# A change to a kernel

A Trainium2 kernel in raw Bass for eight cores. Each change is traced through the code before it is run; then its result is given, and at the end why.

## The inputs

From the reference program:

~~~python
kernel_name = 'mk_seq_postln_d2_jaxref_1024_3e9da8'
~~~

The reference program's inputs, by name, type and shape, before any split over the cores:

~~~text
L0_attn_x: float32 [8, 2048, 1024]
L0_attn_Wq: float32 [1024, 1024]
L0_attn_Wk: float32 [1024, 1024]
L0_attn_Wv: float32 [1024, 1024]
L0_attn_Wo: float32 [1024, 1024]
L0_attn_bo: float32 [1024]
L0_ffn_w_router: float32 [1024]
L0_ffn_W1: float32 [1024, 4096]
L0_ffn_b1: float32 [4096]
L0_ffn_W2: float32 [4096, 1024]
L0_ffn_b2: float32 [1024]
L1_attn_time_decay: float32 [1024]
L1_attn_time_first: float32 [1024]
L1_attn_time_mix_k: float32 [1024]
L1_attn_time_mix_v: float32 [1024]
L1_attn_time_mix_r: float32 [1024]
L1_attn_Wk: float32 [1024, 1024]
L1_attn_Wv: float32 [1024, 1024]
L1_attn_Wr: float32 [1024, 1024]
L1_attn_Wo: float32 [1024, 1024]
L1_ffn_w_r: float32 [1024, 1]
L1_ffn_b_r: float32 [1]
L1_ffn_W1: float32 [1024, 4096]
L1_ffn_b1: float32 [4096]
L1_ffn_W2: float32 [4096, 1024]
L1_ffn_b2: float32 [1024]
~~~

## The kernel

This version passes the check below. Parts that the changes do not touch are left out, as marked.

~~~python
import math
from contextlib import ExitStack
import numpy as np
import itertools
import ml_dtypes
import concourse.bass as bass
import concourse.mybir as mybir
from concourse.bass_utils import run_bass_kernel_spmd
F32 = mybir.dt.float32
BF16 = mybir.dt.bfloat16
AF = mybir.ActivationFunctionType
ALU = mybir.AluOpType
AX = mybir.AxisListType
D = 1024
T = 2048
NC = 8
# ... lines 17 to 20 left out
NTT = 4
BF = ml_dtypes.bfloat16
EPS = 1e-5
NT = T // 128
NSEL = T // 2
NS = NSEL // 128
ROW = D + 4
NX = 5
NMX = 4
NXT = 3
TABLES = 329
def _slopes16():
    s = 2.0 ** (-0.5)
    return [s ** (i + 1) for i in range(16)]
SEMAPHORES = (
    "cp_in const_set id_in rt_in bo_in "
    "xb0_in xb1_in xb2_in xb3_in tri_in bsp_in ev_in "
# ... lines 38 to 51 stand in the diff
        return self[name]
class Mem:
    pass
class Tally:
    def __init__(self, sem, n):
        self.sem, self.n = sem, n
    def inc(self, instruction):
        instruction.then_inc(self.sem, 1)
        self.n += 1
        return self.n
class Kern:
# ... lines 63 to 70 left out
    def dram_in(self, name, shape, dtype=F32):
        self.din[name] = self.nc.dram_tensor(name, shape, dtype, kind="ExternalInput").ap()
        return self.din[name]
    def sb(self, name, shape, dtype=F32, es=None):
        return (es or self.es).enter_context(self.nc.sbuf_tensor(name, shape, dtype))
    def allocate(self):
        nc, sb = self.nc, self.sb
# ... lines 78 to 83 left out
        self.trid = self.dram_in("tri", [128, 128], BF16)
        self.bspd = self.dram_in("biasp", [128, 2 * STEEP * 16])
        self.evd = self.dram_in("keyscale", [128, 16 * H])
        self.w1d = [self.dram_in(f"W1g{i}", [NC, 128, 4 * 1024]) for i in range(2)]
        self.w2d = [self.dram_in(f"W2g{i}", [NC, 128, 4 * 1024]) for i in range(2)]
        self.ktd = self.dram_in("KTh", [128, NC * 1024])
        self.vtd = self.dram_in("VTh", [128, NC * 1024])
        self.rtd = self.dram_in("RTh", [128, NC * 1024])
        self.otd = self.dram_in("OTh", [128, NC * 1024])
        self.xrd = self.dram_in("xrows", [T, D])
        self.bod = self.dram_in("bo_row", [1, D])
# ... lines 95 to 102 stand in the diff
        self.CP = sb("CP", [128, 145])
        self.EPSC = sb("EPSC", [128, 2])
        self.ONE = sb("ONE", [128, 1], BF16)
        self.IDF = sb("IDF", [128, 128])
        self.SL = [self.es.enter_context(nc.psum_tensor(f"SL{i}", [128, 1024], F32))[:] for i in range(2)]
        self.P = [self.SL[i // 2][:, (i % 2) * 512:(i % 2) * 512 + 512] for i in range(4)]
        self.CX = self.es.enter_context(nc.psum_tensor("CX", [128, 1024], F32))[:]
        self.P += [self.CX[:, 0:512], self.CX[:, 512:1024]]
        with ExitStack() as a:
            self.TP = [a.enter_context(nc.psum_tensor(f"TP{i}", [128, 1024], BF16))[:] for i in range(2)]
        self.P += [self.es.enter_context(nc.psum_tensor(f"P{i}", [128, 512], F32))[:] for i in range(6, 8)]
        self.PAIR = [self.SL[0], self.SL[1], self.CX]
# ... lines 115 to 120 left out
            self.ROWS = sb("ROWS", [128, NT * ROW], F32, a)[:].rearrange("p (t d) -> p t d", d=ROW)
        with ExitStack() as a:
            self.W2A = sb("W2A", [128, FC * D], BF16, a)[:]
        self.R = Mem()
# ... lines 125 to 137 left out
            m.BG = sb("BG", [128, D], F32, a)[:]
# ... lines 139 to 148 left out
            self.ROUTE.WR = sb("WR", [128, D], F32, a)[:]
        with ExitStack() as a:
# ... lines 151 to 160 left out
            qk = [sb(f"QK{i}", [128, 2 * T], BF16, a) for i in range(2)]
            self.QT = [q[:, 0:T] for q in qk]
            self.KT = [q[:, T:2 * T] for q in qk]
            self.WO = [self.WQK[:], qk[0][:]]
            self.CTX = [sb(f"CTX{c}", [128, T], BF16, a) for c in range(4)]
            with ExitStack() as b:
                self.WV = [sb(f"WV{i}", [128, 4096], BF16, b)[:] for i in range(2)]
# ... lines 168 to 174 stand in the diff
            m.JQ = sb("JQ", [128, D], BF16, a)[:]
            m.JE = sb("JE", [128, 128], BF16, a)[:]
            m.SUM = sb("stSUM", [128, NT], F32, a)[:]
            m.ZW = sb("stZW", [128, NT], F32, a)[:]
            m.SSQ = sb("stSSQ", [128, NT], F32, a)[:]
            m.M = sb("stM", [128, NT], F32, a)[:]
# ... lines 181 to 194 stand in the diff
            m.TH = sb("stTH", [128, 1], F32, a)[:]
            self.RTAB = sb("RTAB", [128, TABLES], F32, a)
            m.RK = sb("RK", [128, NT], F32, a)[:]
            m.LO = sb("LO", [128, NT], F32, a)[:]
            m.HI = sb("HI", [128, NT], F32, a)[:]
            m.GE = sb("HOTGE", [128, NT * (NS + 1)], F32, a)[:].rearrange("p (t i) -> p t i", i=NS + 1)
            m.HOTB = sb("HOTB", [128, NT * NS], F32, a)[:].rearrange("p (t i) -> p t i", i=NS)
            m.HOTV = sb("HOTV", [128, NT * 3 * NS], BF16, a)[:].rearrange("p (t j i) -> p t j i", j=3, i=NS)
            m.HOTA = sb("HOTA", [128, NT * 128], BF16, a)[:].rearrange("p (t q) -> p t q", q=128)
        with ExitStack() as a:
# ... lines 205 to 211 stand in the diff
            m.ID = sb("ID", [128, NS], mybir.dt.int32, a)[:]
# ... lines 213 to 219 stand in the diff
            m.EE = [sb(f"EE{i}", [128, 1024], F32, a)[:].rearrange("p (i t) -> p i t", i=2) for i in range(3)]
            m.ER = [sb(f"ER{i}", [128, 512], F32, a)[:] for i in range(2)]
            m.MX = [sb(f"MX{i}", [128, 512], F32, a)[:] for i in range(NMX)]
# ... lines 223 to 234 left out
            m.RWK = sb("RWK", [128, NC * T], BF16, a)[:]
# ... lines 236 to 241 left out
    order = []
# ... lines 243 to 251 left out
PROJECTIONS = _projection_order()
# ... lines 253 to 258 left out
def filled(n):
# ... lines 260 to 270 left out
    first = 8 * group_qk(hp + 1, 0, 0)
# ... lines 272 to 274 left out
def attn_tensor(e, k):
    s, P = k.s, k.P
    e.wait_ge(s.const_set, 3)
    def project(i):
# ... lines 279 to 282 left out
        if PROJECTIONS[g][0] == "qk":
            _, hp, tt, which = PROJECTIONS[g]
# ... lines 285 to 289 left out
            mm = e.matmul(out, k.WQK[:, w0:w0 + 128], k.XB[c][:, tt * 512:tt * 512 + 512],
                          start=(c == 0), stop=(c == NC - 1))
        else:
            _, tile, half = PROJECTIONS[g]
            if tile == 0 and c == 0:
                e.wait_ge(s.wv0_in if half == 0 else s.wv1_in, 16)
            mm = e.matmul(out, k.XB[c][:, tile * 128:(tile + 1) * 128],
# ... lines 297 to 299 left out
    def score(hp, qt, kt):
# ... lines 301 to 309 left out
        for i in range(2):
            mm = e.matmul(sl[:, i * 512 + lo:(i + 1) * 512], k.KT[hp % 2][64 * i:64 * i + 64, kt * 128:(kt + 1) * 128],
                          k.QT[hp % 2][64 * i:64 * i + 64, qt * 512 + lo:qt * 512 + 512], start=True, stop=True)
        mm.then_inc(s.s_mm, 1)
    def context(hp, qt, kt):
# ... lines 315 to 323 left out
        for i in range(2):
# ... lines 325 to 327 left out
            mm = e.matmul(P[4 + i][:, lo:512], k.VT[hp // 4][:, v0:v0 + 128],
# ... lines 329 to 331 left out
    order = [(hp, qt, kt) for hp in range(H // 2) for qt in range(NTT) for kt in range(4 * qt + 4)]
# ... lines 333 to 387 left out
def attn_vector(e, k):
    s, P = k.s, k.P
    e.wait_ge(s.ev_in, 16)
    def evict(g):
        e.wait_ge(s.g_mm, g + 1)
        if PROJECTIONS[g][0] == "qk":
            _, hp, tt, which = PROJECTIONS[g]
            dst = k.QT[hp % 2] if which == 0 else k.KT[hp % 2]
            e.tensor_copy(dst[:, tt * 512:tt * 512 + 512], P[6 + g % 2]).then_inc(s.g_ev, 1)
        else:
            _, tile, half = PROJECTIONS[g]
# ... lines 399 to 441 left out
def attn_gpsimd(e, k):
    s = k.s
    def load_x(tt):
        e.dma_start(out=k.XBA[:].rearrange("p (c t) -> p c t", t=T)[:, :, tt * 512:(tt + 1) * 512],
                    in_=k.xT.rearrange("c p t -> p c t")[:, :, tt * 512:(tt + 1) * 512]
                    ).then_inc(s[f"xb{tt}_in"], 16)
    def load_qk(hp):
        w0 = (hp % 2) * 2048
        sem = s.wqk0_in if hp % 2 == 0 else s.wqk1_in
        e.dma_start(out=k.WQK[:, w0:w0 + 1024], in_=k.wqd[hp]).then_inc(sem, 16)
        e.dma_start(out=k.WQK[:, w0 + 1024:w0 + 2048], in_=k.wkd[hp]).then_inc(sem, 16)
# ... lines 453 to 460 left out
    def add_bias(tiles):
        for t in tiles:
            e.tensor_tensor(k.ROWS[:, t, 0:D], k.ROWS[:, t, 0:D], k.BO, ALU.add).then_inc(s.x_bias, 1)
# ... lines 464 to 479 left out
    for g in range(4):
        e.dma_start(out=k.W1A[g], in_=k.w1d[0][g]).then_inc(s[f"w1_{g}_in"], 16)
    e.wait_ge(s.xr3_in, 16)
    add_bias(range(6, 8))
def attn_sync(e, k):
    s = k.s
    rows = k.xrd.rearrange("(t p) d -> p t d", p=128)
    e.wait_ge(s.ctx_mm, STEPS)
    e.dma_start(out=k.ROWS[:, 0:6, 0:D], in_=rows[:, 0:6, :]).then_inc(s.xr0_in, 16)
    e.wait_ge(s.ctx_mm, 4 * STEPS)
    e.dma_start(out=k.ROWS[:, 8:12, 0:D], in_=rows[:, 8:12, :]).then_inc(s.xr1_in, 16)
    e.dma_start(out=k.ROWS[:, 12:16, 0:D], in_=rows[:, 12:16, :]).then_inc(s.xr2_in, 16)
    e.wait_ge(s.normed, 2 * (H // 2) * NTT)
# ... lines 493 to 498 stand in the diff
    if n == 0:
        e.wait_ge(s.normed, 2 * (H // 2) * NTT - 2)
        e.wait_ge(s.cx_out, (H // 2) * NTT)
    else:
        e.wait_ge(s.ek, 4 * NC)
        e.wait_ge(s.ekv, 4 * NC)
        e.wait_ge(s.er, 4 * NC)
    e.wait_ge(s.wo0_in, 16 * (n + 1))
    e.wait_ge(s.wo1_in, 16 * (n + 1))
    e.wait_ge(s.id_in, 16)
    for it in range(NT + 5):
        t = it
# ... lines 511 to 522 stand in the diff
                                  out[:, c * 512:c * 512 + 512], start=(c == 0), stop=(c == NC - 1))
            mm.then_inc(s.rw_mm, 1)
        t = it - 3
        if 0 <= t < NT:
            e.wait_ge(s.score, w + t + 1)
            if t >= 1:
                e.wait_ge(s.row_ev, w + t)
            e.transpose(k.P[6][:, 0:128], m.SC[:, t:t + 1].to_broadcast([128, 128]),
                        k.IDF[:]).then_inc(s.row_mm, 1)
        t = it - 5
        if 1 <= t < NT:
            e.wait_ge(s.cmp_done, w + t + 1)
            if t >= 2:
                e.wait_ge(s.g_sum, (NT - 1) * n + t - 1)
            for u in range(t):
                mm = e.matmul(k.P[7][:, u:u + 1], m.CMP[t % 2][:, 128 * u:128 * u + 128],
                              k.ONE[:], start=True, stop=True)
            mm.then_inc(s.col_mm, 1)
    e.wait_ge(s.row_ev, w + NT)
    if n == 1:
        e.wait_ge(s.rank, 6)
        e.transpose(k.P[6][:, 0:128], m.TC.to_broadcast([128, 128]), k.IDF[:]).then_inc(s.th_mm, 1)
    e.wait_ge(s.rk_done, n + 1)
    for t in range(NT):
        if t % 4 == 0:
# ... lines 548 to 576 stand in the diff
            if n == 1 and t == 0:
# ... lines 578 to 597 stand in the diff
    st = Tally(s.st, 2 * w)
    rk = Tally(s.rank, 2 * n)
    e.wait_ge(s.wr_in, 16 * (n + 1))
    e.memset(m.GS, 0.0)
    e.tensor_reduce(m.SW, m.WR, axis=AX.X, op=ALU.add).then_inc(s.wr_sum, 1)
    e.wait_ge(s.wr_sum, n + 1)
    for it in range(NT + 6):
# ... lines 605 to 617 stand in the diff
            c = slice(t, t + 1)
            e.wait_ge(s.r_exp, w + t + 1)
            e.tensor_tensor(m.B[:, c], m.M[:, c], m.R[:, c], ALU.mult)
            e.scalar_tensor_tensor(m.W[:, c], m.V[:, c], m.R[:, c], m.R[:, c], ALU.mult, ALU.mult).then_inc(s.st_w, 1)
            e.wait_ge(s.st, 2 * (w + t) + 2)
            if n == 0:
                e.tensor_tensor(m.SC[:, c], m.U[:, c], m.R[:, c], ALU.mult).then_inc(s.score, 1)
            else:
                e.tensor_scalar(m.SC[:, c], m.U[:, c], m.R[:, c], k.CP[:, 144:145],
                                ALU.mult, ALU.add).then_inc(s.score, 1)
        t = it
        if t < NT:
# ... lines 630 to 636 stand in the diff
            e.scalar_tensor_tensor(m.V[:, c], m.SUM[:, c], m.M[:, c], m.SSQ[:, c],
                                   ALU.mult, ALU.add).then_inc(s.st_v, 1)
            e.wait_ge(s.z_w, w + t + 1)
            st.inc(e.scalar_tensor_tensor(m.U[:, c], m.M[:, c], m.SW, m.ZW[:, c], ALU.mult, ALU.add))
        t = it - 4
        if 0 <= t < NT:
            if t == 0:
                e.wait_ge(s.rt_in, 16 * (n + 1))
            e.wait_ge(s.row_ev, w + t + 1)
            if t >= 3:
                e.wait_ge(s.col_mm, (NT - 1) * n + t - 2)
            e.tensor_scalar(m.CMP[t % 2][:, 0:128 * t + 128], m.SROW[:, 0:128 * t + 128], m.SC[:, t:t + 1], None,
                            ALU.is_ge, ALU.add, accum_out=m.CGE[:, t:t + 1])
            if t >= 1:
                e.wait_ge(s.cmp_done, w + t)
            e.scalar_tensor_tensor(m.JE, m.SROW[:, 128 * t:128 * t + 128], m.SC[:, t:t + 1], k.RTAB[:, 0:128],
                                   ALU.is_equal, ALU.mult, accum_out=m.EQ[:, t:t + 1]).then_inc(s.cmp_done, 1)
        t = it - 5
        if 1 <= t < NT:
            e.wait_ge(s.col_mm, (NT - 1) * n + t)
            if t >= 2:
                e.wait_ge(s.g_sum, (NT - 1) * n + t - 1)
            e.tensor_tensor(m.GS[:, 0:t], m.GS[:, 0:t], k.P[7][:, 0:t], ALU.add).then_inc(s.g_sum, 1)
    e.wait_ge(s.cmp_done, w + NT)
    c1 = rk.inc(e.tensor_tensor(m.CGE, m.CGE, m.EQ, ALU.subtract))
    e.wait_ge(s.rank, c1)
    c2 = rk.inc(e.tensor_tensor(m.CGE, m.CGE, k.RTAB[:, 128:144], ALU.add))
    e.wait_ge(s.rank, c2)
    e.wait_ge(s.g_sum, (NT - 1) * (n + 1))
    if n == 0:
        e.tensor_tensor(m.RK, m.CGE, m.GS, ALU.subtract).then_inc(s.rk_done, 1)
# ... lines 668 to 674 stand in the diff
        c6 = rk.inc(e.tensor_scalar(m.E1, m.SC, m.TH, None, ALU.is_gt))
        e.wait_ge(s.rank, c6)
        c7 = rk.inc(e.scalar_tensor_tensor(m.E1, m.E1, -2.0 * T, m.CGE, ALU.mult, ALU.add))
        e.wait_ge(s.rank, c7)
        e.tensor_scalar(m.RK, m.E1, 2.0 * T, None, ALU.add).then_inc(s.rk_done, 1)
def slot_tokens(e, k, n):
    s, m, g = k.s, k.ROUTE, k.G
    tab = k.RTAB
    e.wait_ge(s.rk_done, n + 1)
    hv = Tally(s.hot_v, 4 * n)
    v = hv.inc(e.tensor_tensor(m.GE, m.RK.unsqueeze(2).to_broadcast([128, NT, NS + 1]),
                               tab[:, 272:281].unsqueeze(1).to_broadcast([128, NT, NS + 1]), ALU.is_ge))
    e.wait_ge(s.hot_v, v)
    v = hv.inc(e.tensor_reduce(m.HI, m.GE[:, :, 1:NS + 1], axis=AX.X, op=ALU.add))
    b = hv.inc(e.tensor_tensor(m.HOTB, m.GE[:, :, 0:NS], m.GE[:, :, 1:NS + 1], ALU.subtract))
    e.wait_ge(s.hot_v, v)
    v = hv.inc(e.scalar_tensor_tensor(m.LO, m.HI, -128.0, m.RK, ALU.mult, ALU.add))
    e.wait_ge(s.hot_v, b)
# ... lines 693 to 695 left out
    e.wait_ge(s.hot_v, v)
    for b in range(4):
        q = slice(4 * b, 4 * b + 4)
        e.tensor_tensor(m.HOTA[:, q], m.LO[:, q].unsqueeze(2).to_broadcast([128, 4, 128]),
                        tab[:, 144:272].unsqueeze(1).to_broadcast([128, 4, 128]), ALU.is_equal).then_inc(s.hot_a, 1)
    e.wait_ge(s.hot_mm, n + 1)
    ids = k.P[6][:, 256:256 + 3 * NS].rearrange("p (j i) -> p j i", j=3)
    e.tensor_scalar(g.OCC, ids[:, 2], -2.0 * T, 2.0 * T, ALU.mult, ALU.add).then_inc(s.slot_id, 1)
    e.tensor_copy(g.NUM, ids[:, 0]).then_inc(s.slot_id, 1)
    e.wait_ge(s.slot_id, 4 * n + 2)
# ... lines 706 to 746 stand in the diff
        e.wait_ge(s.up_mm, FC * n + 4 * (i + 1))
        e.dma_start(out=k.W1A[i], in_=k.w1d[n][4 + i]).then_inc(s[f"w1_{i}_in"], 16)
        load_w2(2 + i)
    load_w2(6)
    load_w2(7)
    if n == 0:
        e.wait_ge(s.up_mm, FC)
        load_kvr(e, k, 0)
# ... lines 755 to 763 stand in the diff
        if i + NX < NS:
            e.wait_ge(s.sl_p, NS * n + i + 1)
            gather(NS + NX + i)
def xs_load(k, n, j):
    at = 2 * NS * n + j
    return k.G.XS[at % NX], k.s[f"xs{at % NX}_in"], 16 * (at // NX + 1)
def slots_sync(e, k, n):
    s = k.s
    e.wait_ge(s.score, NT * (n + 1))
    e.dma_start(out=k.G.B2, in_=k.b2d[n].to_broadcast([128, D])).then_inc(s.b2_in, 16)
def slots_tensor(e, k, n):
    s, m = k.s, k.G
    w = NS * n
    def turn(i):
# ... lines 778 to 784 stand in the diff
            mm = e.transpose(k.TP[i % 2][:, c * 128:(c + 1) * 128], m.XS16[i % 2][:, c * 128:(c + 1) * 128], k.IDB[:])
        mm.then_inc(s.tp_mm, 1)
    def up(f, half):
        g, q = f // 4, f % 4
        for c in range(NC):
            mm = e.matmul(k.PAIR[f % 3][:, half * 512:half * 512 + 512],
                          k.W1A[g % 4][:, q * 1024 + c * 128:q * 1024 + c * 128 + 128],
                          m.XST[:, c * NSEL + half * 512:c * NSEL + half * 512 + 512],
                          start=(c == 0), stop=(c == NC - 1))
        return mm
    for i in range(4):
        turn(i)
    e.wait_ge(s.tp_ev, w + 4)
    e.wait_ge(s.z_add, NT * (n + 1))
    e.wait_ge(s.w1_0_in, 16 * (2 * n + 1))
# ... lines 800 to 805 left out
    e.wait_ge(s.tp_ev, w + NS)
    for f in range(3):
        up(f, 1).then_inc(s.up_mm, 1)
    for f in range(3, FC):
        if f % 4 == 0:
            e.wait_ge(s[f"w1_{f // 4 % 4}_in"], 16 * (2 * n + f // 16 + 1))
        e.wait_ge(s.gelu, FC * n + f - 2)
        for c in range(NC):
            for half in range(2):
                mm = e.matmul(k.PAIR[f % 3][:, half * 512:half * 512 + 512],
# ... lines 816 to 818 left out
        mm.then_inc(s.up_mm, 1)
    e.wait_ge(s.gelu, FC * (n + 1))
    for i in range(NS):
        if i >= 3:
            e.wait_ge(s.sl_z, w + i - 2)
        for f in range(FC):
            if i == 0 and f % 4 == 0:
                e.wait_ge(s[f"w2_{f // 4}_in"], 16 * (n + 1))
            for half in range(2):
                mm = e.matmul(k.PAIR[i % 3][:, half * 512:half * 512 + 512],
# ... lines 829 to 831 left out
        mm.then_inc(s.dn_mm, 1)
def slots_vector(e, k, n):
# ... lines 834 to 836 left out
    def transposed(i):
        e.wait_ge(s.tp_mm, w + i + 1)
        e.tensor_copy(xst[:, :, 128 * i:128 * i + 128],
# ... lines 840 to 856 stand in the diff
        e.wait_ge(s.gate_d, 1)
        e.reciprocal(g.GATE, g.SSC).then_inc(s.gate, 1)
        e.wait_ge(s.gate, 1)
    e.wait_ge(s.up_mm, FC * (n + 1))
    def prepare(i):
        x, sem, count = xs_load(k, n, NS + i)
        e.wait_ge(sem, count)
        if i >= 2:
            e.wait_ge(s.sl_out, w + i - 1)
        if i == 0:
            e.wait_ge(s.b2_in, 16 * (n + 1))
# ... lines 868 to 878 stand in the diff
            prepare(i + 1)
        st, xp = m.ST[i % 2], m.XP[i % 2]
        e.wait_ge(s.dn_mm, w + i + 1)
        e.wait_ge(s.sl_p, w + i + 1)
        e.scalar_tensor_tensor(xp, k.PAIR[i % 3], g.GATE[:, i:i + 1] if n == 0 else 1.0, xp, ALU.mult, ALU.add,
                               accum_out=st[:, 1:2]).then_inc(s.sl_z, 1)
        e.wait_ge(s.sl_z, w + i + 1)
        e.tensor_scalar(st[:, 2:3], st[:, 1:2], 1.0 / D, None, ALU.mult).then_inc(s.sl_st, 1)
        e.wait_ge(s.sl_st, 2 * (w + i) + 1)
        e.tensor_tensor(st[:, 3:4], st[:, 2:3], st[:, 2:3], ALU.mult).then_inc(s.sl_st, 1)
        e.wait_ge(s.sl_st, 2 * (w + i) + 2)
        e.wait_ge(s.sl_sq, w + i + 1)
        e.scalar_tensor_tensor(st[:, 5:6], st[:, 4:5], 1.0 / D, st[:, 3:4], ALU.mult, ALU.subtract).then_inc(s.sl_v, 1)
        e.wait_ge(s.sl_r, w + i + 1)
        e.scalar_tensor_tensor(st[:, 8:9], st[:, 2:3], -1.0, st[:, 7:8], ALU.mult, ALU.mult).then_inc(s.sl_c, 1)
def slots_scalar(e, k, n):
# ... lines 895 to 904 stand in the diff
        e.activation(g.H[:, f * NSEL:(f + 1) * NSEL], k.PAIR[f % 3], act,
                     bias=k.CP[:, b1 + f:b1 + f + 1], scale=1.0).then_inc(s.gelu, 1)
    for i in range(NS):
        st, xp = m.ST[i % 2], m.XP[i % 2]
        e.wait_ge(s.sl_z, w + i + 1)
        e.activation(m.JS, xp, AF.Square, accum_out=st[:, 4:5]).then_inc(s.sl_sq, 1)
        e.wait_ge(s.sl_v, w + i + 1)
        e.activation(st[:, 6:7], st[:, 5:6], AF.Ln, bias=k.EPSC[:, 0:1]).then_inc(s.sl_ln, 1)
        e.wait_ge(s.sl_ln, w + i + 1)
        e.activation(st[:, 7:8], st[:, 6:7], AF.Exp, scale=-0.5).then_inc(s.sl_r, 1)
        e.wait_ge(s.sl_c, w + i + 1)
        if i >= 2 or n == 1:
            e.wait_ge(s.back0 if i % 2 == 0 else s.back1, 16 * (4 * n + i // 2))
        e.activation(m.OUT[i % 2], xp, AF.Identity, scale=st[:, 7:8], bias=st[:, 8:9]).then_inc(s.sl_out, 1)
NU = NTT * NC
def mix_sync(e, k):
    s, m = k.s, k.R
    e.wait_ge(s.back0, 16 * NS // 2)
    e.wait_ge(s.back1, 16 * NS // 2)
    e.dma_start(out=k.ROUTE.WR, in_=k.wrd[1].to_broadcast([128, D])).then_inc(s.wr_in, 16)
    rows = k.X2.rearrange("(t p) d -> t p d", p=128)
    for t in range(NT):
# ... lines 927 to 947 stand in the diff
                    in_=w[:, c * 1024:(c + 1) * 1024]).then_inc(k.s[f"kvr{c}_in"], 16)
def mix_gpsimd(e, k):
    s, m = k.s, k.R
# ... lines 951 to 954 left out
    def gated(u0, u1):
        for u in range(u0, u1):
            blk, c = u // NC, u % NC
            e.wait_ge(s.rcp, u + 1)
            ee = m.EE[u % 3]
            at = c * T + blk * 512
            e.tensor_tensor(m.RWK[:, at:at + 512], ee[:, 0, :], ee[:, 1, :], ALU.mult).then_inc(s.rwk, 1)
    gated(0, NU - 6)
    e.wait_ge(s.pr_mm, 3 * (NU - 4))
    e.dma_start(out=m.OT[0].rearrange("p (c m) -> p c m", m=512), in_=ot[:, :, 0]).then_inc(s.wo0_in, 16)
    gated(NU - 6, NU - 5)
    e.wait_ge(s.pr_mm, 3 * (NU - 3))
# ... lines 967 to 969 left out
def mix_tensor(e, k):
    s, m, P = k.s, k.R, k.P
    e.wait_ge(s.sl_z, NS)
    free = (s.ek, s.ekv, s.er)
    def turn(j):
        blk, c = j // NC, j % NC
        if c == 0:
            e.wait_ge(s[f"xr{blk}_in"], 16 + 64)
        if j >= 2:
            e.wait_ge(s.xt_ev, j - 1)
        for i in range(4):
            mm = e.transpose(P[4 + j % 2][:, 128 * i:128 * i + 128],
                             m.X2R[(4 * blk + i) % 8][:, c * 128:(c + 1) * 128], k.IDF[:])
        mm.then_inc(s.tt_mm, 1)
    for j in range(AHEAD + 1):
        turn(j)
    for u in range(NU):
        blk, c = u // NC, u % NC
        if blk == 0:
            e.wait_ge(s[f"kvr{c}_in"], 48)
        for i in range(3):
            if u >= 2:
                e.wait_ge(free[i], u - 1)
            for kc in range(NC):
                if c == 0:
                    e.wait_ge(s.lerp, 3 * (blk * NC + kc) + i + 1)
                mm = e.matmul(P[(0, 2, 6)[i] + u % 2], m.KVR[c][:, i * 1024 + kc * 128:i * 1024 + kc * 128 + 128],
                              m.XK[blk % 2][:, i, kc, :], start=(kc == 0), stop=(kc == NC - 1))
            mm.then_inc(s.pr_mm, 1)
        if u + AHEAD + 1 < NU:
            turn(u + AHEAD + 1)
def mix_scalar(e, k):
    s, m, P = k.s, k.R, k.P
    e.wait_ge(s.dn_mm, NS)
    e.activation(m.DEC, k.CP[:, 56:64], AF.Exp).then_inc(s.dec_a, 1)
    e.activation(m.EU, k.CP[:, 64:72], AF.Exp).then_inc(s.dec_a, 1)
    e.wait_ge(s.dec_a, 1)
    e.activation(m.DCOL, m.DEC, AF.Exp, scale=-1.0).then_inc(s.dec_a, 1)
    def scaled(j):
# ... lines 1009 to 1020 left out
        for i in range(3):
# ... lines 1022 to 1024 left out
            e.activation(m.MX[q % NMX], xt[:, 1:513], AF.Identity,
                         scale=k.CP[:, 72 + 8 * i + c:73 + 8 * i + c]).then_inc(s.mx_done, 1)
# ... lines 1027 to 1041 left out
        e.activation(x, x, AF.Exp, scale=-1.0).then_inc(s.rcp, 1)
# ... lines 1043 to 1064 left out
def mix_vector(e, k):
    s, m, P = k.s, k.R, k.P
# ... lines 1067 to 1091 left out
    def chain(u):
# ... lines 1093 to 1104 left out
        e.wait_ge(s.er, u + 1)
        e.wait_ge(s.chain, c2)
        e.scalar_tensor_tensor(ee[:, 1, :], m.ER[u % 2], 1.0, ee[:, 1, :], ALU.add, ALU.mult).then_inc(s.den, 1)
# ... lines 1108 to 1130 left out
def vector_program(e, k):
    s = k.s
    e.memset(k.EPSC[:, 0:1], EPS).then_inc(s.const_set, 1)
    e.memset(k.EPSC[:, 1:2], EPS / 4).then_inc(s.const_set, 1)
# ... lines 1135 to 1150 left out
def sync_program(e, k):
# ... lines 1152 to 1156 left out
    e.dma_start(out=k.BO, in_=k.bod.to_broadcast([128, D])).then_inc(s.bo_in, 16)
    e.dma_start(out=k.CP[:], in_=k.cpack).then_inc(s.cp_in, 16)
    e.dma_start(out=k.ROUTE.WR, in_=k.wrd[0].to_broadcast([128, D])).then_inc(s.wr_in, 16)
    attn_sync(e, k)
    rows_sync(e, k, 0)
    slots_sync(e, k, 0)
# ... lines 1163 to 1170 stand in the diff
    k = Kern()
    with k.nc.Block() as block:
        @block.tensor
        def _(e):
            tensor_program(e, k)
        @block.scalar
        def _(e):
            scalar_program(e, k)
        @block.vector
        def _(e):
            vector_program(e, k)
        @block.gpsimd
        def _(e):
            gpsimd_program(e, k)
        @block.sync
        def _(e):
# ... lines 1187 to 1196 left out
def host_prep(inputs):
# ... lines 1198 to 1261 left out
    d["keyscale"] = keyscale.reshape(128, -1).astype(BF).astype(np.float32)
    d["tri"] = (np.arange(128)[:, None] <= np.arange(128)[None, :]).astype(BF)
    d["bo_row"] = np.asarray(inputs["L0_attn_bo"]).reshape(1, D)
    d["wr_row0"] = np.asarray(inputs["L0_ffn_w_router"]).reshape(1, D)
    d["wr_row1"] = np.asarray(inputs["L1_ffn_w_r"]).reshape(1, D)
    d["b2_row0"] = np.asarray(inputs["L0_ffn_b2"]).reshape(1, D)
    d["b2_row1"] = np.asarray(inputs["L1_ffn_b2"]).reshape(1, D)
    d["eye"] = np.eye(128, dtype=np.float32)
    tables = np.zeros((128, TABLES), np.float32)
    tables[:, 0:128] = np.arange(128)[None, :] >= np.arange(128)[:, None]
# ... lines 1272 to 1282 stand in the diff
    x = np.asarray(inputs["L0_attn_x"])
    B = x.shape[0]
    hp = host_prep(inputs)
# ... lines 1286 to 1289 left out
    for b in range(B):
        m = {k: hp[k] for k in need if k in hp}
        m["xT"] = np.ascontiguousarray(x[b].T)
        m["xrows"] = np.ascontiguousarray(x[b])
        in_maps.append(m)
    res = run_bass_kernel_spmd(nc, in_maps, core_ids=list(range(B)))
    out = np.stack([np.asarray(r["y"]) for r in res.results])
    return out.astype(np.float32)
~~~

## The check

Each version is built for the chip and then run in the instruction-level simulator with its race detector on. The run must end, and the outputs must be finite and agree with the reference within bounds. A version can fail by a data race, a semaphore race, a deadlock, NaN or inf, wrong values, a read of memory that it has not written, or a refusal by the build. The simulator fills memory that was never written with NaN and refuses most reads of bytes that still belong to an earlier tile. The race detector takes semaphore waits and drains, with what follows from them, as order. Queue order serves between TensorE's matmuls and transposes, except in the row-tile case below; on another engine it does not order a compute instruction's write after an earlier compute instruction's read, whatever the distance. It also counts as data races, when nothing orders them, two engines on one PSUM bank and 32-partition quadrant, reads included; two matmuls from different row tiles of one tiling mode into one bank and quadrant; and two Pool instructions in which different Q7 cores both read or both write the same 16 partitions, the cores being counted from each operand's start partition. A wait on an engine's compute instruction covers its earlier compute instructions. Most reads of SBUF or PSUM bytes last written under another tensor's name are refused, padding included.

## Change 1, to the kernel above

~~~diff
--- before.py
+++ after.py
@@ -38,14 +38,14 @@
     "wv0_in wv1_in wqk0_in wqk1_in e_set g_mm g_ev "
     "s_mm exp_done masked ctx_mm cx_out inv normed "
     "wo0_in wo1_in xr0_in xr1_in xr2_in xr3_in x_bias wr_in wr_sum "
-    "rw_mm z_add z_w z_sq st st_v act_ln r_exp score st_w a_exp x1_done x2_done "
-    "x2a_out x2b_out row_mm row_ev cmp_done col_mm g_sum rank rk_done th_mm x1a_out x1b_out "
-    "hot_v hot_a hot_mm slot_id "
-    "idb_set xs0_in xs1_in xs2_in xs3_in xs4_in xs_cast xs_sc gate_e gate_d gate tp_mm tp_ev w1_0_in w1_1_in w1_2_in w1_3_in up_mm gelu "
+    "rw_mm z_add z_w z_sq st st_v act_ln r_exp score st_w x2_done "
+    "x2_out row_mm row_ev cmp_done col_mm g_sum rank rk_done th_mm ia_exp part "
+    "hot_v hot_a hot_w hot_mm aux_mm slot_id aux "
+    "idb_set xs0_in xs1_in xs2_in xs3_in xs4_in xs_cast ia_2 gate_e gate_d gate tp_mm tp_ev w1_0_in w1_1_in w1_2_in w1_3_in up_mm gelu "
     "w2_0_in w2_1_in w2_2_in w2_3_in w2_4_in w2_5_in w2_6_in w2_7_in b2_in dn_mm "
     "sl_b sl_p sl_z sl_sq sl_st sl_v sl_ln sl_r sl_c sl_out back0 back1 "
     "kvr0_in kvr1_in kvr2_in kvr3_in kvr4_in kvr5_in kvr6_in kvr7_in dec_a mix_set "
-    "res0_in res1_in res2_in res3_in xt_ev carry ab_in cab tt_mm mx_done lerp pr_mm ek er ekv chain den rcp_a rcp rwk "
+    "res0_in res1_in xt_ev carry ab_in cab tt_mm mx_done lerp pr_mm ek er ekv chain den rcp_a rcp rwk "
 ).split()
 class Sems(dict):
     def __getattr__(self, name):
@@ -95,8 +95,7 @@
         self.wrd = [self.dram_in(f"wr_row{n}", [1, D]) for n in range(2)]
         self.b2d = [self.dram_in(f"b2_row{n}", [1, D]) for n in range(2)]
         self.idfd = self.dram_in("eye", [128, 128])
-        self.rtd_ = self.dram_in("rank_tables", [128, TABLES])
-        self.X1 = [nc.dram_tensor(f"X1{n}", [T, ROW], F32, kind="Internal").ap() for n in range(2)]
+        self.rtd_ = [self.dram_in(f"rank_tables{n}", [128, TABLES]) for n in range(2)]
         self.X2 = nc.dram_tensor("X2", [T, D], F32, kind="Internal").ap()
         self.y = nc.dram_tensor("y", [T, D], F32, kind="ExternalOutput").ap()
         self.NEXT = [self.X2, self.y]
@@ -168,7 +167,11 @@
             self.CTX += [sb(f"CTX{c}", [128, T], BF16, a) for c in range(4, NC)]
         with ExitStack() as a:
             m = self.ROUTE
-            m.TWICE = [sb(f"TWICE{i}", [128, D], F32, a)[:] for i in range(2)]
+            with ExitStack() as b:
+                m.VAL = sb("VAL", [128, 2 * NT], F32, b)[:].rearrange("p (v t) -> p v t", v=2)
+                m.PART = sb("PART", [128, NT * 6], BF16, b)[:].rearrange("p (t v j) -> p t v j", v=2, j=3)
+                m.HOTW = sb("HOTW", [128, NT * 6 * NS], BF16, b)[:].rearrange("p (t j i) -> p t j i", j=6, i=NS)
+            sb("pad3", [128, 2 * D], F32, a)
             m.SROW = sb("SROWB", [128, T], F32, a)[:]
             m.CMP = [sb(f"CMP{i}", [128, T], BF16, a)[:] for i in range(2)]
             m.JW = sb("JW", [128, D], BF16, a)[:]
@@ -181,14 +184,14 @@
             m.V = sb("stV", [128, NT], F32, a)[:]
             m.R = sb("stR", [128, NT], F32, a)[:]
             m.B = sb("stB", [128, NT], F32, a)[:]
-            m.SC = self.ROWS[:, :, D]
+            m.SC = sb("stSC", [128, NT], F32, a)[:]
             m.U = sb("stU", [128, NT], F32, a)[:]
             m.W = sb("stW", [128, NT], F32, a)[:]
             m.A2 = sb("stA2", [128, NT], F32, a)[:]
             m.CGE = sb("stCGE", [128, NT], F32, a)[:]
             m.EQ = sb("stEQ", [128, NT], F32, a)[:]
             m.GS = sb("stGS", [128, NT], F32, a)[:]
-            m.E = sb("stE", [128, NT], F32, a)[:]
+            m.LA = sb("stLA", [128, NT], F32, a)[:]
             m.E1 = sb("stE1", [128, NT], F32, a)[:]
             m.SW = sb("SW", [128, 1], F32, a)[:]
             m.TC = sb("stTC", [128, 1], F32, a)[:]
@@ -205,7 +208,7 @@
             m = self.G = Mem()
             m.H = sb("Hs", [128, FC * NSEL], BF16, a)[:]
             m.XST = sb("XST", [128, NC * NSEL], BF16, a)[:]
-            m.XS = [sb(f"XSB{i}", [128, ROW], F32, a)[:] for i in range(NX)]
+            m.XS = [sb(f"XSB{i}", [128, D], F32, a)[:] for i in range(NX)]
             m.XS16 = [sb(f"XSH{i}", [128, D], BF16, a)[:] for i in range(2)]
             m.B2 = sb("B2R", [128, D], F32, a)[:]
             self.IDB = sb("IDB", [128, 128], BF16, a)
@@ -213,7 +216,10 @@
             m.BACK = sb("BACK", [128, NS], mybir.dt.int32, a)[:]
             m.NUM = sb("NUM", [128, NS], F32, a)[:]
             m.OCC = sb("OCC", [128, NS], F32, a)[:]
-            m.SSC = sb("SSC", [128, NS], F32, a)[:]
+            m.AUX = sb("AUX", [128, 2 * NS], F32, a)[:].rearrange("p (v i) -> p v i", v=2)
+            m.IA = m.AUX[:, 0]
+            m.SSC = m.AUX[:, 1]
+            m.IA2 = sb("IA2", [128, NS], F32, a)[:]
             m.GATE = sb("GATE", [128, NS], F32, a)[:]
         with ExitStack() as a:
             m = self.R
@@ -493,6 +499,8 @@
     e.dma_start(out=k.ROWS[:, 6:8, 0:D], in_=rows[:, 6:8, :]).then_inc(s.xr3_in, 16)
 def biased_before(t):
     return t + 1 if t < 6 else t - 1 if t >= 8 else t + 9
+def row_tile(n, p):
+    return p if n == 0 else (p + NT // 2) % NT
 def rows_tensor(e, k, n):
     s, m = k.s, k.ROUTE
     w = NT * n
@@ -511,12 +519,13 @@
         if t < NT:
             if n == 0 and t == 12:
                 e.wait_ge(s.normed, 2 * (H // 2) * NTT)
-            if n == 1 and t % 4 == 0:
-                e.wait_ge(s.rwk, 8 * (t // 4 + 1))
+            d = row_tile(n, t)
+            if n == 1 and t in (0, 4):
+                e.wait_ge(s.rwk, 8 * (d // 4 + 1))
             if t >= 3:
                 e.wait_ge(s.z_add, w + t - 2)
             for c in range(NC):
-                src = k.CTX[c][:, t * 128:t * 128 + 128] if n == 0 else k.R.RWK[:, c * T + t * 128:c * T + t * 128 + 128]
+                src = k.CTX[c][:, d * 128:d * 128 + 128] if n == 0 else k.R.RWK[:, c * T + d * 128:c * T + d * 128 + 128]
                 for half in range(2):
                     out = k.WO[half] if n == 0 else k.R.OT[half]
                     mm = e.matmul(k.PAIR[t % 3][:, half * 512:half * 512 + 512], src,
@@ -548,29 +557,39 @@
             e.wait_ge(s.hot_a, 4 * n + t // 4 + 1)
         mm = e.matmul(k.P[6][:, 256:256 + 3 * NS], m.HOTA[:, t, :], m.HOTV[:, t], start=(t == 0), stop=(t == NT - 1))
     mm.then_inc(s.hot_mm, 1)
+    e.wait_ge(s.hot_w, n + 1)
+    for t in range(NT):
+        mm = e.matmul(k.P[7][:, 256:256 + 6 * NS], m.HOTA[:, t, :], m.HOTW[:, t], start=(t == 0), stop=(t == NT - 1))
+    mm.then_inc(s.aux_mm, 1)
 def rows_scalar(e, k, n):
     s, m = k.s, k.ROUTE
     w = NT * n
-    ln = Tally(s.act_ln, 2 * w)
+    ln = Tally(s.act_ln, 5 * w)
     for it in range(NT + 3):
         t = it
         if t < NT:
             e.wait_ge(s.z_add, w + t + 1)
-            e.activation(m.JQ, k.ROWS[:, t, 0:D], AF.Square, accum_out=m.SSQ[:, t:t + 1]).then_inc(s.z_sq, 1)
-        t = it - 1
-        if 0 <= t < NT:
-            e.wait_ge(s.st_w, w + t + 1)
-            a2 = ln.inc(e.activation(m.A2[:, t:t + 1], m.W[:, t:t + 1], AF.Ln, scale=1.0 / D, bias=k.EPSC[:, 1:2]))
-            e.activation(k.ROWS[:, t, 0:D], k.ROWS[:, t, 0:D], AF.Identity, scale=m.R[:, t:t + 1],
-                         bias=m.B[:, t:t + 1]).then_inc(s.x1_done, 1)
-            e.wait_ge(s.act_ln, a2)
-            e.activation(m.A2[:, t:t + 1], m.A2[:, t:t + 1], AF.Exp, scale=-0.5).then_inc(s.a_exp, 1)
+            e.activation(m.JQ, k.ROWS[:, row_tile(n, t), 0:D], AF.Square, accum_out=m.SSQ[:, t:t + 1]).then_inc(s.z_sq, 1)
         t = it
         if t < NT:
             e.wait_ge(s.st_v, w + t + 1)
             r = ln.inc(e.activation(m.R[:, t:t + 1], m.V[:, t:t + 1], AF.Ln, scale=1.0 / D, bias=k.EPSC[:, 0:1]))
             e.wait_ge(s.act_ln, r)
             e.activation(m.R[:, t:t + 1], m.R[:, t:t + 1], AF.Exp, scale=-0.5).then_inc(s.r_exp, 1)
+        t = it - 1
+        if 0 <= t < NT:
+            c = slice(t, t + 1)
+            row = k.ROWS[:, row_tile(n, t), 0:D]
+            e.wait_ge(s.st_w, w + t + 1)
+            a = ln.inc(e.activation(m.LA[:, c], m.W[:, c], AF.Ln, scale=1.0 / D, bias=k.EPSC[:, 1:2]))
+            e.wait_ge(s.act_ln, a)
+            a = ln.inc(e.activation(m.A2[:, c], m.LA[:, c], AF.Exp, scale=-0.5))
+            e.wait_ge(s.act_ln, a)
+            ln.inc(e.activation(m.B[:, c], m.B[:, c], AF.Identity, scale=m.A2[:, c]))
+            a = ln.inc(e.activation(m.A2[:, c], m.R[:, c], AF.Identity, scale=m.A2[:, c]))
+            e.wait_ge(s.act_ln, a)
+            e.wait_ge(s.z_w, w + t + 1)
+            e.activation(row, row, AF.Identity, scale=m.A2[:, c], bias=m.B[:, c]).then_inc(s.x2_done, 1)
         t = it - 3
         if 0 <= t < NT:
             e.wait_ge(s.row_mm, w + t + 1)
@@ -578,20 +597,31 @@
                 e.wait_ge(s.rwk, NU)
             e.activation(m.SROW[:, 128 * t:128 * t + 128], k.P[6][:, 0:128],
                          AF.Identity).then_inc(s.row_ev, 1)
+        if it == NT:
+            e.activation(m.VAL[:, 0], m.LA, AF.Exp, scale=0.5).then_inc(s.ia_exp, 1)
 def rows_gpsimd(e, k, n):
     s, m = k.s, k.ROUTE
-    w = NT * n
+    pt = Tally(s.part, 6 * n)
     if n == 1:
         e.wait_ge(s.rwk, NU)
-    for t in range(NT):
-        if n == 1 and t < 12 and t % 3 == 1:
-            g = t // 3
+        for g in range(4):
+            e.wait_ge(s.z_add, NT + 2 * g + 2)
             e.dma_start(out=k.W1A[g], in_=k.w1d[1][g]).then_inc(s[f"w1_{g}_in"], 16)
-        e.wait_ge(s.a_exp, w + t + 1)
-        e.wait_ge(s.x1_done, w + t + 1)
-        if t >= 2 or n == 1:
-            e.wait_ge(s.x2a_out if t % 2 == 0 else s.x2b_out, 16 * (8 * n + t // 2))
-        e.tensor_scalar(m.TWICE[t % 2], k.ROWS[:, t, 0:D], m.A2[:, t:t + 1], None, ALU.mult).then_inc(s.x2_done, 1)
+    e.wait_ge(s.score, NT * (n + 1))
+    v = pt.inc(e.tensor_copy(m.VAL[:, 1], m.SC))
+    e.wait_ge(s.part, v)
+    e.wait_ge(s.ia_exp, n + 1)
+    part = m.PART.rearrange("p t v j -> p v t j")
+    for j in range(3):
+        v = pt.inc(e.tensor_copy(part[:, :, :, j], m.VAL))
+        e.wait_ge(s.part, v)
+        if j < 2:
+            v = pt.inc(e.tensor_tensor(m.VAL, m.VAL, part[:, :, :, j], ALU.subtract))
+            e.wait_ge(s.part, v)
+    e.wait_ge(s.hot_v, 4 * n + 3)
+    e.tensor_tensor(m.HOTW, m.HOTB.unsqueeze(2).to_broadcast([128, NT, 6, NS]),
+                    m.PART.rearrange("p t v j -> p t (v j)").unsqueeze(3).to_broadcast([128, NT, 6, NS]),
+                    ALU.mult).then_inc(s.hot_w, 1)
 def rows_vector(e, k, n):
     s, m = k.s, k.ROUTE
     w = NT * n
@@ -605,13 +635,20 @@
         t = it
         if t < NT:
             e.wait_ge(s.rw_mm, w + t + 1)
-            if t == 0:
-                e.memset(k.ROWS[:, :, D + 1:ROW], 0.0)
+            row = k.ROWS[:, row_tile(n, t), 0:D]
+            before = row
             if n == 0:
                 e.wait_ge(s.x_bias, biased_before(t))
+            elif t < 8:
+                if t == 0:
+                    e.wait_ge(s.mx_done, 3 * NU)
+                    e.wait_ge(s.carry, 2 * NU)
+                    e.wait_ge(s.ab_in, NU)
+                    e.wait_ge(s.pr_mm, 3 * NU)
+                before = k.R.X2R[t]
             else:
-                e.wait_ge(s[f"res{residual_group(t)}_in"], 16 * RESIDUAL_TILES[residual_group(t)])
-            e.scalar_tensor_tensor(k.ROWS[:, t, 0:D], k.PAIR[t % 3], 1.0, k.ROWS[:, t, 0:D], ALU.mult, ALU.add,
+                e.wait_ge(s.res0_in if t < 13 else s.res1_in, 16 * (5 if t < 13 else 3))
+            e.scalar_tensor_tensor(row, k.PAIR[t % 3], 1.0, before, ALU.mult, ALU.add,
                                    accum_out=m.SUM[:, t:t + 1]).then_inc(s.z_add, 1)
         t = it - 1
         if 0 <= t < NT:
@@ -630,7 +667,7 @@
             c = slice(t, t + 1)
             e.wait_ge(s.z_add, w + t + 1)
             mean = st.inc(e.tensor_scalar(m.M[:, c], m.SUM[:, c], -1.0 / D, None, ALU.mult))
-            e.scalar_tensor_tensor(m.JW, k.ROWS[:, t, 0:D], 1.0, m.WR, ALU.mult, ALU.mult,
+            e.scalar_tensor_tensor(m.JW, k.ROWS[:, row_tile(n, t), 0:D], 1.0, m.WR, ALU.mult, ALU.mult,
                                    accum_out=m.ZW[:, c]).then_inc(s.z_w, 1)
             e.wait_ge(s.st, mean)
             e.wait_ge(s.z_sq, w + t + 1)
@@ -668,7 +705,7 @@
     else:
         c3 = rk.inc(e.tensor_tensor(m.CGE, m.CGE, m.GS, ALU.subtract))
         e.wait_ge(s.rank, c3)
-        rk.inc(e.scalar_tensor_tensor(m.E, m.CGE, NSEL - 1.0, m.SC, ALU.is_equal, ALU.mult, accum_out=m.TC))
+        rk.inc(e.scalar_tensor_tensor(m.V, m.CGE, NSEL - 1.0, m.SC, ALU.is_equal, ALU.mult, accum_out=m.TC))
         e.wait_ge(s.th_mm, 1)
         c5 = rk.inc(e.tensor_reduce(m.TH, k.P[6][:, 0:128], axis=AX.X, op=ALU.add))
         e.wait_ge(s.rank, c5)
@@ -706,41 +743,37 @@
     e.scalar_tensor_tensor(g.ID, ids[:, 1], 128.0, g.NUM, ALU.mult, ALU.add).then_inc(s.slot_id, 1)
     e.wait_ge(s.slot_id, 4 * n + 3)
     e.tensor_tensor(g.BACK, g.ID, g.OCC, ALU.add).then_inc(s.slot_id, 1)
+    e.wait_ge(s.aux_mm, n + 1)
+    e.tensor_reduce(g.AUX, k.P[7][:, 256:256 + 6 * NS].rearrange("p (v j i) -> p v i j", v=2, j=3),
+                    axis=AX.X, op=ALU.add).then_inc(s.aux, 1)
 def rows_sync(e, k, n):
-    s, m = k.s, k.ROUTE
+    s = k.s
     if n == 0:
         e.wait_ge(s.cx_out, (H // 2) * NTT)
-        e.dma_start(out=k.RTAB[:], in_=k.rtd_).then_inc(s.rt_in, 16)
+        e.dma_start(out=k.RTAB[:], in_=k.rtd_[0]).then_inc(s.rt_in, 16)
     out = k.NEXT[n].rearrange("(t p) d -> t p d", p=128)
-    first = k.X1[n].rearrange("(t p) d -> t p d", p=128)
     for t in range(NT):
-        e.wait_ge(s.score, NT * n + t + 1)
-        e.wait_ge(s.x1_done, NT * n + t + 1)
-        e.dma_start(out=first[t], in_=k.ROWS[:, t, :]).then_inc(s.x1a_out if t % 2 == 0 else s.x1b_out, 16)
+        d = row_tile(n, t)
         e.wait_ge(s.x2_done, NT * n + t + 1)
-        e.dma_start(out=out[t], in_=m.TWICE[t % 2]).then_inc(s.x2a_out if t % 2 == 0 else s.x2b_out, 16)
+        e.dma_start(out=out[d], in_=k.ROWS[:, d, 0:D]).then_inc(s.x2_out, 16)
 def slots_gpsimd(e, k, n):
     s, g = k.s, k.G
     def gather(j):
         buf, sem, count = xs_load(k, n, j)
-        e.indirect_dma_start(out=buf, out_offset=None, in_=k.X1[n],
+        e.indirect_dma_start(out=buf, out_offset=None, in_=k.NEXT[n],
                              in_offset=bass.IndirectOffsetOnAxis(ap=g.ID[:, j % NS:j % NS + 1], axis=0)
                              ).then_inc(sem, 16)
     def load_w2(i):
         e.dma_start(out=k.W2A[:, i * 4096:(i + 1) * 4096], in_=k.w2d[n][i]).then_inc(s[f"w2_{i}_in"], 16)
     e.wait_ge(s.slot_id, 4 * n + 3)
-    e.wait_ge(s.x1a_out, 16 * 8 * (n + 1))
-    e.wait_ge(s.x1b_out, 16 * 8 * (n + 1))
+    e.wait_ge(s.x2_out, 16 * NT * (n + 1))
     for j in range(NS):
         if j >= NX:
             e.wait_ge(s.xs_cast, NS * n + j - NX + 1)
         gather(j)
-    e.wait_ge(s.x2_done, NT * (n + 1))
     load_w2(0)
     load_w2(1)
     e.wait_ge(s.xs_cast, NS * (n + 1))
-    if n == 0:
-        e.wait_ge(s.xs_sc, NS)
     for j in range(NS, NS + NX):
         gather(j)
     for i in range(4):
@@ -755,9 +788,6 @@
     e.wait_ge(s.slot_id, 4 * n + 4)
     for i in range(NS):
         e.wait_ge(s.sl_out, NS * n + i + 1)
-        if i == 0:
-            e.wait_ge(s.x2a_out, 16 * 8 * (n + 1))
-            e.wait_ge(s.x2b_out, 16 * 8 * (n + 1))
         e.indirect_dma_start(out=k.NEXT[n], out_offset=bass.IndirectOffsetOnAxis(ap=g.BACK[:, i:i + 1], axis=0),
                              in_=k.SLOT.OUT[i % 2], in_offset=None, bounds_check=T - 1,
                              oob_is_err=False).then_inc(s.back0 if i % 2 == 0 else s.back1, 16)
@@ -778,7 +808,7 @@
         e.wait_ge(s.xs_cast, w + i + 1)
         if i == 0:
             e.wait_ge(s.idb_set, n + 1)
-            e.wait_ge(s.slot_id, 4 * n + 4)
+            e.wait_ge(s.aux, n + 1)
         if i >= 2:
             e.wait_ge(s.tp_ev, w + i - 1)
         for c in range(NC):
@@ -840,17 +870,11 @@
                       k.TP[i % 2].rearrange("p (c t) -> p c t", c=NC)).then_inc(s.tp_ev, 1)
     slot_tokens(e, k, n)
     e.tensor_copy(k.IDB[:], k.IDF[:]).then_inc(s.idb_set, 1)
+    if n == 0:
+        e.wait_ge(s.aux, 1)
+        e.tensor_scalar(g.IA2, g.IA, 2.0, None, ALU.mult).then_inc(s.ia_2, 1)
     for j in range(NS):
-        buf, sem, count = xs_load(k, n, j)
-        e.wait_ge(sem, count)
-        if j >= 2:
-            e.wait_ge(s.tp_mm, w + j - 1)
-        if n == 0:
-            e.tensor_copy(g.SSC[:, j:j + 1], buf[:, D:D + 1]).then_inc(s.xs_sc, 1)
-        e.tensor_copy(g.XS16[j % 2], buf[:, 0:D]).then_inc(s.xs_cast, 1)
-        if j >= 1:
-            transposed(j - 1)
-    transposed(NS - 1)
+        transposed(j)
     if n == 0:
         e.wait_ge(s.gate_e, 1)
         e.tensor_scalar(g.SSC, g.SSC, 1.0, None, ALU.add).then_inc(s.gate_d, 1)
@@ -868,11 +892,13 @@
         if n == 0:
             if i >= 1:
                 e.wait_ge(s.sl_p, i)
+            else:
+                e.wait_ge(s.ia_2, 1)
             e.tensor_scalar(m.BG, g.B2, g.GATE[:, i:i + 1], None, ALU.mult).then_inc(s.sl_b, 1)
             e.wait_ge(s.sl_b, i + 1)
-            e.scalar_tensor_tensor(m.XP[i % 2], x[:, 0:D], 2.0, m.BG, ALU.mult, ALU.add).then_inc(s.sl_p, 1)
+            e.scalar_tensor_tensor(m.XP[i % 2], x, g.IA2[:, i:i + 1], m.BG, ALU.mult, ALU.add).then_inc(s.sl_p, 1)
         else:
-            e.scalar_tensor_tensor(m.XP[i % 2], x[:, 0:D], 1.0, g.B2, ALU.mult, ALU.add).then_inc(s.sl_p, 1)
+            e.scalar_tensor_tensor(m.XP[i % 2], x, g.IA[:, i:i + 1], g.B2, ALU.mult, ALU.add).then_inc(s.sl_p, 1)
     prepare(0)
     for i in range(NS):
         if i + 1 < NS:
@@ -895,10 +921,14 @@
     s, g, m = k.s, k.G, k.SLOT
     w = NS * n
     act, b1 = (AF.Gelu_apprx_tanh, 8) if n == 0 else (AF.Gelu, 96)
-    e.wait_ge(s.x2a_out, 16 * 8 * (n + 1))
-    e.wait_ge(s.x2b_out, 16 * 8 * (n + 1))
+    e.wait_ge(s.aux, n + 1)
+    for j in range(NS):
+        buf, sem, count = xs_load(k, n, j)
+        e.wait_ge(sem, count)
+        if j >= 2:
+            e.wait_ge(s.tp_mm, w + j - 1)
+        e.activation(g.XS16[j % 2], buf, AF.Identity, scale=g.IA[:, j:j + 1]).then_inc(s.xs_cast, 1)
     if n == 0:
-        e.wait_ge(s.xs_sc, NS)
         e.activation(g.SSC, g.SSC, AF.Exp, scale=-1.0).then_inc(s.gate_e, 1)
     for f in range(FC):
         e.wait_ge(s.up_mm, FC * n + f + 1)
@@ -927,21 +957,14 @@
         if t >= 8 and t % 4 == 0:
             e.wait_ge(s.tt_mm, NC * (t // 4 - 1))
         e.dma_start(out=m.X2R[t % 8], in_=rows[t]).then_inc(s[f"xr{t // 4}_in"], 16)
-    for t in range(NT):
-        if t == 0:
-            e.wait_ge(s.pr_mm, 3 * 3 * NC)
+    e.wait_ge(s.pr_mm, 3 * 3 * NC)
+    for t in range(NT // 2):
         if t == 5:
             e.wait_ge(s.pr_mm, 3 * NU)
             e.wait_ge(s.lerp, 3 * NU)
-            e.wait_ge(s.mx_done, 3 * NU)
-            e.wait_ge(s.den, NU)
-        if t == 8:
-            e.wait_ge(s.rwk, NU)
-            e.dma_start(out=k.RTAB[:], in_=k.rtd_).then_inc(s.rt_in, 16)
-        e.dma_start(out=k.ROWS[:, t, 0:D], in_=rows[t]).then_inc(s[f"res{residual_group(t)}_in"], 16)
-def residual_group(t):
-    return 0 if t < 5 else t // 4
-RESIDUAL_TILES = (5, 3, 4, 4)
+        e.dma_start(out=k.ROWS[:, t, 0:D], in_=rows[t]).then_inc(s.res0_in if t < 5 else s.res1_in, 16)
+    e.wait_ge(s.rwk, NU)
+    e.dma_start(out=k.RTAB[:], in_=k.rtd_[1]).then_inc(s.rt_in, 16)
 def load_kvr(e, k, c):
     for i, w in enumerate((k.ktd, k.vtd, k.rtd)):
         e.dma_start(out=k.R.KVR[c][:, i * 1024:(i + 1) * 1024],
@@ -1163,8 +1186,7 @@
     mix_sync(e, k)
     rows_sync(e, k, 1)
     slots_sync(e, k, 1)
-    e.wait_ge(s.x2a_out, 16 * NT)
-    e.wait_ge(s.x2b_out, 16 * NT)
+    e.wait_ge(s.x2_out, 16 * NT * 2)
     e.wait_ge(s.back0, 16 * NS)
     e.wait_ge(s.back1, 16 * NS)
 def build():
@@ -1272,11 +1294,14 @@
     tables[:, 128:144] = 128 * (NT - 1 - np.arange(NT))[None, :]
     tables[:, 144:272] = np.arange(128)[None, :]
     tables[:, 272:281] = 128 * np.arange(NS + 1)[None, :]
-    numbers = tables[:, 281:329].reshape(128, NT, 3)
-    numbers[:, :, 0] = np.arange(128)[:, None]
-    numbers[:, :, 1] = np.arange(NT)[None, :]
-    numbers[:, :, 2] = 1
-    d["rank_tables"] = tables
+    for n in range(2):
+        table = tables.copy()
+        numbers = table[:, 281:329].reshape(128, NT, 3)
+        numbers[:, :, 0] = np.arange(128)[:, None]
+        numbers[:, :, 1] = np.array([row_tile(n, p) for p in range(NT)])[None, :]
+        numbers[:, :, 2] = 1
+        table[:, 281:329] = numbers.reshape(128, NT * 3)
+        d[f"rank_tables{n}"] = table
     return d
 _PROG = []
 def kernel(**inputs):
~~~

### Trace

1. The diff in order:
- Semaphores: drops a_exp, x1_done, x2a_out, x2b_out, x1a_out, x1b_out, xs_sc, res2_in, res3_in; adds x2_out, ia_exp, part, hot_w, aux_mm, aux, ia_2.
- DRAM: `X1` goes; `rank_tables` becomes two inputs.
- SBUF: TWICE becomes VAL, PART, HOTW beneath `pad3`; SC becomes stSC; E becomes LA; XS shrinks to D columns; AUX, IA, IA2 appear, and SSC becomes `m.AUX[:, 1]`.
- rows_tensor: `row_tile` order, rwk waits, 16 matmuls into P[7] columns 256 to 303.
- rows_scalar: LA, A2, B and the in-place row output; VAL[:, 0].
- rows_gpsimd: W1A loads, PART and HOTW instead of TWICE.
- rows_vector: residual from X2R or ROWS.
- slot_tokens, rows_sync, slots_*: AUX reduction, one output DMA per tile, gather from NEXT, cast moved to ScalarE.
- mix_sync, final wait, host tables.

2. Counts in rows_scalar. `ln = Tally(s.act_ln, 5 * w)` has w = 16n. Each tile increments once for the Ln of R, then for LA, the Exp, B and the second A2: five. Sixteen tiles give 80, and n = 1 starts at 80. The numbers agree. At it = 0 only R of tile 0 runs (act_ln 1); at it = 1 R of tile 1 makes 2, then tile 0 brings 3 to 6.

3. Stage order. Tile t's second stage waits `s.st_w, w + t + 1`, which VectorE raises after r_exp of t. ScalarE raises r_exp at it = t, one trip earlier, so no cycle appears. VectorE's write of B carries no increment, but the W instruction after it raises st_w, and a wait on an engine's compute instruction covers its earlier compute instructions. B is readable.

4. ScalarE hazards within the tile, t = 0, n = 0. The lines are `a = ln.inc(e.activation(m.A2[:, c], m.LA[:, c], AF.Exp, scale=-0.5))`, then `e.wait_ge(s.act_ln, a)` with a = 4, then `ln.inc(e.activation(m.B[:, c], m.B[:, c], AF.Identity, scale=m.A2[:, c]))` (count 5), then directly `a = ln.inc(e.activation(m.A2[:, c], m.R[:, c], AF.Identity, scale=m.A2[:, c]))` (count 6). Does something order the count-6 write of A2[:, 0] after the count-5 read of the same column as scale? The returned count 5 is discarded and the next wait is for 6, after the write is issued. The wait for 4 precedes both. Between the two instructions nothing stands. The check says queue order on an engine other than TensorE does not order a write after an earlier read. The overlap is exact: four bytes per partition, on all tiles, both n. This is an unordered read and write.

5. Rest of that stage: the row output waits act_ln 6, covering B and A2, and z_w for VectorE's JW read of the row. ScalarE's Square read of the row precedes an act_ln wait on later ScalarE work. Those close.

6. `if it == NT` writes VAL[:, 0] from LA. The last LA (t = 15) is issued at it = 16 earlier in the trip and waited. ROUTE's GpSimd reader waits `ia_exp, n + 1`. Closed.

7. GpSimd chain: part increments are the SC copy, three copies and two subtractions, six, matching `6 * n`. Each copy is waited before VAL is rewritten, and each subtraction before the next copy, so this chain, unlike the one on ScalarE, guards its write after read. `hot_v, 4 * n + 3` is GE, HI, HOTB: the third increment. HOTW is then legal SBUF work.

8. PSUM: the aux matmuls write P[7] columns 256 to 303, inside one bank of 512 fp32. Does a VectorE read of P[7] by g_sum overlap? hot_mm work follows rk_done, which follows the g_sum wait. TP[0] and TP[1] are allocated and released before P6 and P7, so they probably share those banks; `turn(0)` now waits `s.aux, n + 1`, the VectorE reduction of P[7], which also covers its earlier P[6] reads. Closed.

9. Row mapping, n = 1. p = 0 gives d = 8, p = 7 gives 15, p = 8 gives 0. `before = k.R.X2R[t]` for t = 0 is the buffer last loaded with row tile 8, since mix_sync fills `X2R[t % 8]`; agreement. For t = 8 to 12 the wait is res0_in at 80 (five loads), then res1_in at 48 (three). Counts agree. rwk waits: t = 0 asks 8*3 = 24, t = 4 asks 32 = NU. Later tiles need no more.

10. x2_out: sixteen DMAs share it, but every wait is for the full 256 or 512, so the partial-fill hazard the Trainium skill describes for semaphores shared by DMAs in flight does not arise. The gathers now read NEXT[n], which the scatter also writes. `gather(NS + NX + i)` follows scatter i with only a sl_p wait. Rows of different slots are meant to be distinct, so overlap depends on how the indirect access is tracked; this stays a second, weaker candidate.

11. Slots: ScalarE waits aux, loads each XS, raises xs_cast; TensorE's turn raises tp_mm; VectorE's `transposed(j)` raises tp_ev; turn i ≥ 2 waits tp_ev i - 1. With j = 2 the cast waits tp_mm 1. No circular wait is visible. IA2 is guarded by ia_2 at i = 0.

12. Weighing. The sums, banks, row order and new semaphores close. The unguarded write of A2[:, c] right behind B's read as scale is present on every schedule, met at the first tile of layer 0, well before the scatter question. The forecast is a reported data race on stA2.

Verdict before the run: it fails with a data race (chance of passing: 10 in 100).

### Result

The version failed with a data race.

~~~text
RaceCondition: Single-core race (core 0)
READ(y) without proper synchronization with prior op WRITE(y) that updates S_back0 to 96, but this READ only waited on S_back0 >= 80. Both are SDMA packets (numbered per (queue, engine) ring, over the whole run, in the order their producers registered them): prior is packet #123 on SWDGE queue 0 (qPoolDynamic) engine 4; current is packet #124 on SWDGE queue 0 (qPoolDynamic) engine 15: different SDMA engines of one queue, and nothing but a waited semaphore orders packets across engines. Remedy: wait the earlier DMA's semaphore before issuing the later one, or keep every packet of one destinatio [cut]
Prior Instruction I-13427 :  PL DMACopy out=[dt.float32@y_set:[[1024, 2048], [1, 1024]]] in=[dt.float32@OUTs0_set:[[1024, 128], [1, 1024]], dt.int32@BACK_set+2:[[8, 128], [1, 1]], R[Pool_val_2047_13425]] queue=qPoolDynamic mode=Copy oob_is_err=False cce_op=AluOpType.bypass single_packet=False ant_dge_precooked=False  update:S[S_back0]+=16
Current Instruction I-13430 :  PL DMACopy out=[dt.float32@XSB1_set:[[1024, 128], [1, 1024]]] in=[dt.float32@y_set:[[1024, 2048], [1, 1024]], dt.int32@ID_set+7:[[8, 128], [1, 1]], R[Pool_last_index]] queue=qPoolDynamic mode=Copy oob_is_err=True cce_op=AluOpType.bypass single_packet=False ant_dge_precooked=False  update:S[S_xs1_in]+=16
  Fil
~~~

## Trying a fix

In layer 1, `S_back0` starts at 64; scatters 0 and 2 raise it to 80 and 96. So `BACK_set+2` is scatter 2, and `ID_set+7` is `gather(NS + NX + 2)`, which follows it with only 80 waited. `ALU.is_gt` leaves out the token of rank `NSEL - 1`, so slot 1023 (tile 7, partition 127) is empty. Its one-hot sums are zero and ID is 0: it reads row 0 of `y`, which scatter 2 likely wrote. Step 10 took all rows as distinct. The change set this off by gathering from `k.NEXT[n]` instead of X1. Waiting for scatter 2 would leave later scatters free to write row 0 during the read. An empty slot must read no row: BACK already holds 4096 there and ID elsewhere, so every second-pass gather takes BACK with the bound.

~~~diff
--- before.py
+++ after.py
@@ -761,7 +761,8 @@
     def gather(j):
         buf, sem, count = xs_load(k, n, j)
+        ids = g.ID if j < NS else g.BACK
         e.indirect_dma_start(out=buf, out_offset=None, in_=k.NEXT[n],
-                             in_offset=bass.IndirectOffsetOnAxis(ap=g.ID[:, j % NS:j % NS + 1], axis=0)
-                             ).then_inc(sem, 16)
+                             in_offset=bass.IndirectOffsetOnAxis(ap=ids[:, j % NS:j % NS + 1], axis=0),
+                             bounds_check=T - 1, oob_is_err=j < NS).then_inc(sem, 16)
     def load_w2(i):
         e.dma_start(out=k.W2A[:, i * 4096:(i + 1) * 4096], in_=k.w2d[n][i]).then_inc(s[f"w2_{i}_in"], 16)
@@ -775,4 +776,5 @@
     load_w2(1)
     e.wait_ge(s.xs_cast, NS * (n + 1))
+    e.wait_ge(s.slot_id, 4 * n + 4)
     for j in range(NS, NS + NX):
         gather(j)
~~~

Occupied slots name distinct rows, and in the second pass the empty slot now issues no read of `y`. Its buffer partition keeps an earlier finite row, which IA = 0 cancels, and its scatter is skipped as before. The added wait names the fourth `slot_id` increment, already made before `aux`, so no cycle arises. Risks are how a skipped gather row is treated, and a hidden fault: step 4's A2 pair was not the one reported, though both layers' row stages precede this message. Chance of passing: 80 in 100.

The patched version passed the check.

The pass confirms that dropping the empty slot's read ends the reported race, and with `s.score`, `s.act_ln` and the A2 lines untouched, nothing else was reported; it was not run on a chip. It does not name the row, and that the empty slot's sums are zero rests on left-out lines, which fill `HOTV`. This is a cure, and gathers and scatters still overlap freely. The added slot_id wait is more than needed: xs_cast already follows aux, which follows BACK. The bound also reaches the first-pass gathers, where `oob_is_err` stays true.

## Why change 1 failed

The rule, from the message and the Trainium skill's DMA page: sharing one queue does not order packets across SDMA engines; a waited semaphore does. Before the change the gathers read `k.X1[n]`, a tensor that no scatter writes, and that separate tensor was the protection.

With one shared tensor, occupied slots stay safe because their rows are distinct. An empty slot has no row of its own, so its index must name none, or its read must be ordered against the scatters.

On a chip (not run) the harm is likely nil: the empty slot has IA = 0, and its BACK lies past `bounds_check=T - 1`.

The trace in hindsight. The outcome was reached by a wrong cause: step 4 placed the race on stA2. Step 10 had the real pair, gather after scatter i "with only a sl_p wait", but ranked it "a second, weaker candidate".

Step 12 is false: "The forecast is a reported data race on stA2"; the report is on y. Step 4's "unordered read and write" is not borne out as a reported fault: the patched version keeps both ScalarE lines and passes. Why the detector accepts them is not printed.

Step 10's "Rows of different slots are meant to be distinct" overlooks the empty slot. Other counts recomputed: 5 × 16 = 80, columns 256 to 303, 24 and 32, 256 and 512 all hold. Step 8 guessed the bank reuse with "probably".

To carry over. When a gather is moved to the tensor that a scatter in the same loop writes, check whether any slot's index, an empty slot's included, names a row that another slot's scatter may write, and either keep that slot from reading the row or order the gather against every scatter that may write it.
